# A change to a kernel

A Trainium2 kernel in raw Bass. Each change is traced through the code before it is run; then its result is given, and at the end why.

## The inputs

From the reference program:

~~~python
kernel_name = 'mk_adaln_attn_ffn_d1_seqx_r4_553b1d'
~~~

The reference program's inputs, by name, type and shape:

~~~text
x: float32 [8, 512, 256]
cond_1024: float32 [8, 256]
L0_cond_Wx: float32 [256, 256]
L0_cond_Wh: float32 [256, 256]
L0_cond_b: float32 [256]
L0_attn_A_log: float32 [64]
L0_attn_D: float32 [256]
L0_attn_C_re: float32 [256, 64]
L0_attn_C_im: float32 [256, 64]
L0_attn_log_dt: float32 [256]
L0_cond2_W_f: float32 [256, 256]
L0_cond2_b_f: float32 [256]
L0_cond2_W_i: float32 [256, 256]
L0_cond2_b_i: float32 [256]
L0_cond2_W_h: float32 [256, 256]
L0_cond2_b_h: float32 [256]
L0_ffn_router_w: float32 [256, 16]
L0_ffn_router_b: float32 [16]
L0_ffn_w_gate: float32 [16, 256, 352]
L0_ffn_w_up: float32 [16, 256, 352]
L0_ffn_w_down: float32 [16, 352, 256]
L0_ffn_sw_gate: float32 [256, 352]
L0_ffn_sw_up: float32 [256, 352]
L0_ffn_sw_down: float32 [352, 256]
~~~

## The kernel

This version passes the check below. Parts that the changes do not touch are left out, as marked.

~~~python
from contextlib import ExitStack
import concourse.bass as bass
from concourse import mybir
F32 = mybir.dt.float32
I32 = mybir.dt.int32
BF16 = mybir.dt.bfloat16
F32R = mybir.dt.float32r
ACT = mybir.ActivationFunctionType
ALU = mybir.AluOpType
AX = mybir.AxisListType
P = 128
B, S, D = 8, 512, 256
C = D // P
TB = S // P
R = B * TB
Q = 32
J = P // Q
W = D // J
FILL = 256
G = 8
NST = 64
NH = NST // Q
NG = D // J
CG = 4
NCH = NG // CG
F = 352
FT = [(0, 128), (128, 128), (256, 96)]
NE, K = 16, 2
CAP = int(-(-1.25 * B * S * K // NE))
CT = CAP // P
HALF = CAP // 2
DX = D + 1
XG = 2 * CT * DX
EW = 2 * C * F + 3 * D
N = B * S
NOWHERE = 2 * K * N
PIECES = 8
BACK = 4
EPS = 1e-8
WARM = 8
TURNS = [[(0, t, 6, t) for t in range(4)], [(1, t, 7, t) for t in range(4)], [(c, 4, 6, c) for c in range(2)]]
FIRST = ((0, 2), (1, 3), (4, 5))
EARLY = 2
def build(nc, x_tok, x_steps, h0_rec, h0_gate, wx_d, wh_d, b_rec_d, a_bc_d, a_q_d, dt_bc_d, dt_q_d, c_q_d, d_k_d,
          gate_w, gate_b, router_w, router_b, sh_gate, sh_up, sh_down, ex_gate, ex_up, ex_down,
          ident_d, consts_d, iota_t_d, tri_d, resets_d, iota_e_d, rows_to_d, out, stage):
    k_pad = nc.dram_tensor("k_pad", [D, 2 * P], F32).ap()
    slots_in = nc.dram_tensor("slots_in", [NE * CAP, DX], F32).ap()
    results = nc.dram_tensor("results", [K * N, D], F32).ap()
    with ExitStack() as ctx:
        def sb(name, shape, dt=F32):
            return ctx.enter_context(nc.sbuf_tensor(name, shape, dt))
        def sem(name):
            return ctx.enter_context(nc.semaphore(name))
# ... lines 55 to 70 left out
        rw = sb("rw", [P, C, NE])
        rb = sb("rb", [P, NE])
        ident = sb("ident", [P, P])
        consts = sb("consts", [P, 8])
# ... lines 75 to 86 left out
        big = shared.enter_context(nc.sbuf_tensor("big", [P, R * D], F32))
        uT = big[:, :].rearrange("p (k t b) -> p k t b", k=C, b=B)
        hidT = big[:, :].rearrange("p (c r t) -> p c r t", c=C, t=P)
        tok = shared.enter_context(nc.sbuf_tensor("tok", [P, R * DX], F32))
        u_tok = tok[:, 0:R * D].rearrange("p (g j r) -> p g j r", j=J, r=R)
        hid_tok = tok[:, :].rearrange("p (r d) -> p r d", d=DX)
        mid = shared.enter_context(nc.sbuf_tensor("mid", [P, R * D], F32))
        x1T = mid[:, :].rearrange("p (c r t) -> p c r t", c=C, t=P)
        arena = shared.enter_context(nc.sbuf_tensor("arena", [P, 11776], F32))
        def part(at, shape):
            n = 1
            for s in shape:
                n *= s
            v = arena[:, at:at + n]
            if len(shape) == 2:
                return v.rearrange("p (a b) -> p a b", a=shape[0])
            if len(shape) == 3:
                return v.rearrange("p (a b c) -> p a b c", a=shape[0], b=shape[1])
            if len(shape) == 4:
                return v.rearrange("p (a b c d) -> p a b c d", a=shape[0], b=shape[1], c=shape[2])
            return v
        tp = part(0, [2, CG, J, P + NST])
        qx = part(6144, [2, CG * NH, P])
# ... lines 110 to 121 left out
        lgT = part(8000, [2, 512])
        swg = part(9100, [C, F])
        swu = part(9804, [C, F])
        swd = part(10508, [3, D])
        sact3 = mid[:, 6416:7952].rearrange("p (f t) -> p f t", f=3)
        ssil = part(8000, [2, 512])
# ... lines 128 to 136 left out
        def place(name, shape, dt=F32R):
            return ctx.enter_context(nc.sbuf_tensor(name, shape, dt))
# ... lines 139 to 154 left out
        ps = ctx.enter_context(nc.psum_tensor("ps", [P, 8, 512], F32))
# ... lines 156 to 172 left out
        s_ew = [sem("s_ew0"), sem("s_ew1")]
        s_xg = [sem("s_xg0"), sem("s_xg1")]
        block = ctx.enter_context(nc.Block())
        first = ((wx, wx_d), (tri, tri_d), (brow, b_rec_d), (wh, wh_d), (h0r, h0_rec))
        loads = ((a_q, a_q_d), (dt_q, dt_q_d), (a_bc, a_bc_d),
                 (dt_bc, dt_bc_d), (c_q, c_q_d), (d_k, d_k_d), (consts, consts_d), (iota_t, iota_t_d))
        late = ((ident, ident_d), (h0g, h0_gate), (gw, gate_w), (gb, gate_b), (rw, router_w), (rb, router_b),
                (resets, resets_d), (iota_e, iota_e_d), (rows_to, rows_to_d))
        FIRST_LOADED, LOADED, LATE = 16 * len(first), 16 * len(loads), 16 * len(late)
        def sums_at(group, t):
            return ps[:, 2 * group + t % 2, t // 2 * W:(t // 2 + 1) * W]
        def u_out(engine, copy, half, done):
            for n in range(half, 2 * C * TB, 2):
                tb, k, bq = n // (2 * C), n // 2 % C, n % 2
                engine.wait_ge(s_utr, n + 1)
                for j in range(J):
                    last = copy(u_tok[:, Q * k:Q * k + Q, j, :].rearrange("p g (b t) -> p g b t", t=TB)[:, :, 4 * bq:4 * bq + 4, tb],
                                ps[:, 2 + n % 4, :].rearrange("p (b j g) -> p j g b", b=4, j=J)[:, j])
                last.then_inc(done, 1)
        @block.sync
        def _(sp):
# ... lines 194 to 203 left out
            def ahead(i, z):
                sp.wait_ge(s_xdone, 2 * i + z + 1)
                sp.dma_start(xst[:, z], x_steps[bass.ds(2 * i + 2 + z, 1)].rearrange("o p k t b -> (o p) k t b")).then_inc(s_xs[z], 16)
# ... lines 207 to 224 left out
            def toeplitz(z, chunk):
                for g in range(CG):
                    sp.dma_start(tp[:, z, g, :, 0:P], kt[:, :, bass.ds(chunk * CG + g, 1), :].rearrange("p j o t -> p j (o t)")).then_inc(s_t0[z], 16)
            for z in range(2):
                toeplitz(z, z)
# ... lines 230 to 240 left out
            if stage == 2:
                sp.wait_ge(s_hid, 2 * B)
                sp.dma_start(out.rearrange("p r d -> p (r d)"), big[:]).then_inc(s_out, 16)
                sp.wait_ge(s_out, 16)
                return
            sp.wait_ge(s_x1, NCH)
            sp.dma_start(swg, sh_gate).then_inc(s_sw, 16)
            sp.dma_start(swu, sh_up).then_inc(s_sw, 16)
            sp.dma_start(swd, sh_down).then_inc(s_sw, 16)
            def weights(z, e):
                sp.dma_start(gate_of(ew[:, z]), ex_gate[bass.ds(e, 1)].rearrange("o p c f -> (o p) c f")).then_inc(s_ew[z], 16)
                sp.dma_start(up_of(ew[:, z]), ex_up[bass.ds(e, 1)].rearrange("o p c f -> (o p) c f")).then_inc(s_ew[z], 16)
                sp.dma_start(down_of(ew[:, z]), ex_down[bass.ds(e, 1)].rearrange("o p c f -> (o p) c f")).then_inc(s_ew[z], 16)
            def inputs(z, e):
                sp.dma_start(xg[:, z], slots_in[bass.ds(e * CAP, CAP)].rearrange("(t p) d -> p t d", p=P)).then_inc(s_xg[z], 16)
# ... lines 256 to 279 left out
        def _(pool):
# ... lines 281 to 283 left out
            def decay_args(z, chunk, done):
                d = dta_q[:, bass.ds(CG * chunk, CG), :].rearrange("p g h -> p (g h)")
                pool.tensor_tensor(qx[:, z], d.unsqueeze(2).to_broadcast([P, CG * NH, P]), iota_t[:].unsqueeze(1).to_broadcast([P, CG * NH, P]), ALU.mult).then_inc(done, 1)
            def power_args(z, chunk):
                pool.tensor_tensor(tp[:, z, :, :, P:P + NST].rearrange("p g j n -> p (g j) n"), dt_bc[:, bass.ds(CG * chunk, CG), :].rearrange("p g j -> p (g j)").unsqueeze(2).to_broadcast([P, CG * J, NST]),
                                   a_bc[:].unsqueeze(1).to_broadcast([P, CG * J, NST]), ALU.mult).then_inc(s_pa, 1)
            pool.wait_ge(s_const, LOADED)
            pool.wait_ge(s_dta, 1)
            decay_args(0, 0, s_kq)
            zeros = zero[:, 0:C * G * B].rearrange("p (k t b) -> p k t b", k=C, b=B)
            def keep(i, half):
                group = hring[:, G * half:G * half + G][:, ::-1].rearrange("p t k b -> p k t b")
                pool.wait_ge(s_zero, 1)
                pool.wait_ge(s_h, 4 * G * i + 2 * G * half + 2 * G + 2)
                pool.tensor_tensor(uT[:, :, bass.ds(i * (-2 * G) + (S - G - G * half), G), :], group, zeros, ALU.add).then_inc(s_hist, 1)
            with pool.Fori(0, NCH - 1) as i:
                keep(i, 0)
                pool.wait_ge(s_zero, 1)
                pool.wait_ge(s_kmm, i + 1)
                decay_args(0, i + 1, s_kq)
                keep(i, 1)
            with pool.Fori(NCH - 1, S // G // 2) as i:
                for half in range(2):
                    keep(i, half)
            pool.wait_ge(s_kmm, NCH)
            pool.wait_ge(s_dtm, 4)
            power_args(0, 0)
            power_args(1, 1)
            decay_args(0, 0, s_qa)
            decay_args(1, 1, s_qa)
            def conv_args(s, z):
                pool.wait_ge(s_zero, 1)
                pool.wait_ge(s_tmm, s + 1)
                power_args(z, s + 2)
                pool.wait_ge(s_zero, 1)
                pool.wait_ge(s_qmm, 2 * s + 2)
                decay_args(z, s + 2, s_qa)
            with pool.Fori(0, NCH // 2 - 1) as i:
                for z in range(2):
                    conv_args(2 * i + z, z)
            if stage == 1:
                return
            def gate_products(n, b, z):
# ... lines 327 to 329 left out
                pool.wait_ge(s_r, n + 1)
                pool.tensor_tensor(v(4), v(0), v(2), ALU.mult).then_inc(s_ap, 1)
                if started:
                    pool.wait_ge(s_zero, 1)
                    pool.wait_ge(s_cs, n - 1)
                pool.tensor_tensor(v(5), v(1), v(2), ALU.mult).then_inc(s_ip, 1)
                pool.wait_ge(s_zero, 1)
                pool.wait_ge(s_ip, n + 1)
                pool.wait_ge(s_fic, 3 * n + 3)
                pool.tensor_tensor(v(5), v(5), v(3), ALU.mult).then_inc(s_new, 1)
                if started:
                    hidden_sum(n - 2, b - 1, z)
                if started or n == 1:
                    scaled_new(n - 1, 1 - z)
            def scaled_new(n, z):
                pool.wait_ge(s_zero, 1)
                pool.wait_ge(s_q, n + 1)
                pool.wait_ge(s_new, n + 1)
                pool.tensor_tensor(gbuf[:, z, 5], gbuf[:, z, 5], gbuf[:, z, 7], ALU.mult).then_inc(s_w, 1)
            def hidden_sum(n, b, z):
                pool.wait_ge(s_zero, 1)
                pool.wait_ge(s_cs, n + 1)
                pool.tensor_tensor(hidT[:, z, bass.ds(TB * b, TB), :].rearrange("p r t -> p (r t)"), gbuf[:, z, 7], gbuf[:, z, 6], ALU.add).then_inc(s_hid, 1)
            for z in range(2):
                gate_products(z, 0, z)
# ... lines 355 to 362 left out
            def add_hidden(b):
                for c in range(C):
                    pool.wait_ge(s_hev, 2 * b + c + 1)
                    pool.tensor_tensor(xtok[:, 4 * b:4 * b + 4, c * P:(c + 1) * P], xtok[:, 4 * b:4 * b + 4, c * P:(c + 1) * P],
                                       hid_tok[:, 4 * b:4 * b + 4, c * P:(c + 1) * P], ALU.add).then_inc(s_hadd, 1)
            def early_products(b):
                for f, (f0, fw) in enumerate(FT):
                    pool.wait_ge(s_ssil, 3 * b + f + 1)
                    if b >= 1:
                        pool.wait_ge(s_sdn, b)
                    pool.tensor_tensor(sact3[0:fw, f], early_sil[0:fw, f], early_up[0:fw, f], ALU.mult).then_inc(s_sact, 1)
            early_products(0)
            for b in range(B // 2):
# ... lines 376 to 382 left out
            for k in range(K):
# ... lines 384 to 387 left out
                for r in range(R):
                    pool.indirect_dma_start(out=slots_in[:, :], out_offset=bass.IndirectOffsetOnAxis(ap=idx[:, k, r:r + 1], axis=0),
                                            in_=hid_tok[:, r, :], in_offset=None, bounds_check=NE * CAP - 1, oob_is_err=False).then_inc(s_sc, 16)
            def weights_lo(i, z, wait):
                pool.wait_ge(s_zero, 1)
                pool.wait_ge(s_whi, 2 * i + z + 1)
                if wait:
                    pool.wait_ge(s_edn, 10 * i + 5 * z - 5)
                pool.tensor_tensor(ew_lo[z][:], ew[:, z], ew_hi[:, z].bitcast(F32), ALU.subtract).then_inc(s_wlo, 1)
            def expert(i, z, first, more):
# ... lines 398 to 405 left out
                for t in range(CT):
                    pool.wait_ge(s_eev, 10 * i + 5 * z + t + 1)
                    pool.wait_ge(s_zero, 1)
                    pool.indirect_dma_start(out=results[:, :], out_offset=bass.IndirectOffsetOnAxis(ap=dest[:, z, t:t + 1], axis=0),
                                            in_=yo[:, z, t], in_offset=None, bounds_check=K * N - 1, oob_is_err=False).then_inc(s_yst[z], 16)
            pool.wait_ge(s_yz, 16 * NCH)
            weights_lo(0, 0, False)
# ... lines 413 to 416 left out
        def _(pe):
# ... lines 418 to 420 left out
            def keep_up(columns):
                nc.tensor.matmul(ps[:, 6, 0:columns], zero16[:, 0:P], zero16[:, 0:columns], start=True, stop=True)
            def kernel_sums(piece):
                half, h = piece // NH, piece % NH
                at = slice(half * P // 2, (half + 1) * P // 2)
                for j in range(CG):
                    last = nc.tensor.matmul(ps[Q * j:Q * j + J, 4, at], cblk[:, j, h], qx[:, 0, NH * j + h, at], start=piece == 0, stop=h == NH - 1,
                                            skip_group_check=True, tile_position=(0, Q * j))
                if piece == 2 * NH - 1:
                    last.then_inc(s_kmm, 1)
            def xpart(bank, t):
                for k in range(C):
                    for j in range(J):
                        nc.tensor.matmul(sums_at(bank, t)[Q * j:Q * j + B], xst[:, bank, k, t], wx[:, k, j * W:(j + 1) * W],
                                         start=t < 2 and k == 0, stop=False, skip_group_check=True, tile_position=(0, Q * j))
                for j in range(J):
                    last = nc.tensor.matmul(sums_at(bank, t)[Q * j:Q * j + B], tri[0:1, 1, 0:B], brow[:, j * W:(j + 1) * W],
                                            start=False, stop=False, skip_group_check=True, tile_position=(0, Q * j))
                return last
# ... lines 440 to 446 left out
            def steps(i, bank, more, kernel):
                for t in range(G):
                    n = bank * G + t
                    for k in range(C):
                        pe.wait_ge(s_h, 4 * G * i + 2 * n + k + 1)
                        for j in range(J):
                            last = nc.tensor.matmul(sums_at(bank, t)[Q * j:Q * j + B], hring[:, (n - 1) % (2 * G), k], wh[:, k, j * W:(j + 1) * W],
                                                    start=False, stop=True, skip_group_check=True, tile_position=(0, Q * j))
                    last.then_inc(s_sum, 1)
                    if more:
                        if t == 0:
                            pe.wait_ge(s_xs[1 - bank], 16 * i + 16 + 16 * bank)
                        last = xpart(1 - bank, t)
                        if t == G - 1:
                            last.then_inc(s_xdone, 1)
                    if kernel and 11 <= n < 11 + 2 * NH:
                        if n == 11:
                            pe.wait_ge(s_ps0, 1)
                            pe.wait_ge(s_kqe, i + 1)
                            pe.wait_ge(s_kc, i + 1)
                        kernel_sums(n - 11)
                        continue
                    keep_up(FILL if more else 512)
            IT = S // G // 2
# ... lines 471 to 490 left out
            def own_block(s, z, wait):
                pe.wait_ge(s_ust, s + 1)
                pe.wait_ge(s_pe, s + 1)
                pe.wait_ge(s_t0[z], 8 * CG * (s - z) + 16 * CG)
                for g in range(CG):
                    if wait and g % 2 == 0:
                        pe.wait_ge(s_y, 2 * s - 3 + g // 2)
                    o = (g % 2) * (P + NST)
# ... lines 499 to 505 left out
            def carried(s, z):
                pe.wait_ge(s_ps0, 1)
                pe.wait_ge(s_xc, s + 1)
                pe.wait_ge(s_qe, s + 1)
                for g in range(CG):
                    o = (g % 2) * (P + NST)
# ... lines 512 to 518 left out
            def by_time(s, z, wait):
                pe.wait_ge(s_y, 2 * s + 2)
                if wait:
                    pe.wait_ge(s_x1, s - 1)
                for g in range(CG):
                    last = nc.tensor.transpose(ps[:, 4 + z, g * P:(g + 1) * P], ysb[:, z, g], ident[:])
                last.then_inc(s_ytr, 1)
                keep_up(512)
# ... lines 527 to 543 left out
            if stage == 1:
                return
            def x1_turned(b):
                for c in range(C):
                    if b >= 4:
                        pe.wait_ge(s_hev, 2 * (b - 4) + c + 1)
                    elif b >= 1:
                        pe.wait_ge(s_x1ev, 2 * (b - 1) + c + 1)
                    for tb in range(TB):
                        last = nc.tensor.transpose(ps[:, 6 + c, tb * P:(tb + 1) * P], xtok[:, 4 * b + tb, c * P:(c + 1) * P], ident[:])
                    last.then_inc(s_x1tr, 1)
            def hid_turned(b):
                pe.wait_ge(s_hid, 2 * b + 2)
                for c in range(C):
                    if b + 3 < B:
                        pe.wait_ge(s_x1ev, 2 * (b + 3) + c + 1)
                    else:
                        pe.wait_ge(s_hev, 2 * (b - 1) + c + 1)
                    for tb in range(TB):
                        last = nc.tensor.transpose(ps[:, 6 + c, tb * P:(tb + 1) * P], hidT[:, c, 4 * b + tb, :], ident[:])
                    last.then_inc(s_htr, 1)
            pe.wait_ge(s_x1, NCH)
            x1_turned(0)
            for b in range(B):
                if b + 1 < B:
                    x1_turned(b + 1)
                pe.wait_ge(s_x1ev, 2 * b + 2)
                for z in range(2):
                    if b >= 1:
                        pe.wait_ge(s_fic, 3 * (2 * b + z) - 3)
                    for q in range(3):
                        for c in range(C):
                            last = nc.tensor.matmul(ps[:, 3 * z + q, :], gw[:, q, c, z * P:(z + 1) * P], x1T[:, c, 4 * b:4 * b + 4, :].rearrange("p r t -> p (r t)"), start=c == 0, stop=c == C - 1)
                    last.then_inc(s_gmm, 1)
                if 2 <= b < B - 1:
                    hid_turned(b - 2)
            if stage == 2:
                return
            pe.wait_ge(s_sw, 48)
            def shared_gate_up(b, f, gate, up):
                f0, fw = FT[f]
                for w, bank in ((swg, gate), (swu, up)):
                    for c in range(C):
                        last = nc.tensor.matmul(ps[0:fw, bank, :], w[:, c, f0:f0 + fw], hidT[:, c, 4 * b:4 * b + 4, :].rearrange("p r t -> p (r t)"), start=c == 0, stop=c == C - 1)
                last.then_inc(s_smm, 1)
            def shared_down(b):
                pe.wait_ge(s_sact, 3 * b + 3)
                if b >= 1:
                    pe.wait_ge(s_sacc, b)
                for tb in range(TB):
                    for f, (f0, fw) in enumerate(FT):
                        last = nc.tensor.matmul(ps[:, 4 + tb // 2, (tb % 2) * D:(tb % 2 + 1) * D], sact3[0:fw, f, tb * P:(tb + 1) * P], swd[0:fw, f], start=f == 0, stop=f == 2)
                last.then_inc(s_sdn, 1)
            pe.wait_ge(s_fic, 6 * B - 3)
            shared_gate_up(0, 0, *FIRST[0])
            hid_turned(B - 3)
            pe.wait_ge(s_fic, 6 * B)
            for f in range(1, 3):
                shared_gate_up(0, f, *FIRST[f])
            hid_turned(B - 2)
            hid_turned(B - 1)
            pe.wait_ge(s_hev, 2 * B)
            for b in range(B):
                for c in range(C):
                    last = nc.tensor.matmul(ps[Q * (b % J):Q * (b % J) + NE, 6 + b // J, :].rearrange("p (r t) -> p r t", r=TB), rw[:, c], hidT[:, c, 4 * b:4 * b + 4, :],
                                            start=c == 0, stop=c == C - 1, tile_position=(0, Q * (b % J)))
            last.then_inc(s_lg, 1)
            pe.wait_ge(s_lge, 1)
            for q in range(2):
                for tb in range(TB):
                    last = nc.tensor.transpose(ps[:, 6 + q, tb * P:(tb + 1) * P], lgT[:, q, tb * P:(tb + 1) * P], ident[:])
            last.then_inc(s_ltr, 1)
            def inputs_turned(i, z, units):
                pe.wait_ge(s_xg[z], 16 * i + 16)
                for u in units:
                    if u == 2:
                        pe.wait_ge(s_xev, 6 * i + 3 * z + 1)
                    for c, t, bank, at in TURNS[u]:
                        last = nc.tensor.transpose(ps[:, bank, at * P:(at + 1) * P], xg[:, z, t, c * P:(c + 1) * P], ident[:])
                    last.then_inc(s_xtr, 1)
            def shared_next(b, f):
                nf = 3 * b + f
                if nf - 2 < 3 * EARLY:
                    pe.wait_ge(s_ssil, nf - 1)
                else:
                    pe.wait_ge(s_sact, nf - 1)
                shared_gate_up(b, f, nf % 2, 2 + nf % 2)
            for b in range(B):
                if b >= 1:
                    shared_next(b, 1)
                    shared_next(b, 2)
                if b == 1:
                    pe.wait_ge(s_cnt, 1)
                    for h in range(2):
                        last = nc.tensor.matmul(ps[:, 6 + h, :], tri[:, h], rt[:, 9], start=True, stop=True)
                    last.then_inc(s_rank, 1)
                if b + 1 < B:
                    shared_next(b + 1, 0)
                if b == 0:
                    pe.wait_ge(s_ssil, 3)
                if b == B - 1:
                    inputs_turned(0, 0, (0, 1))
                shared_down(b)
            def expert(i, z, first, more):
                pe.wait_ge(s_xev, 6 * i + 3 * z + 3)
                pe.wait_ge(s_wlo, 2 * i + z + 1)
                for m in range(6):
                    hf, f = m // 3, m % 3
                    f0, fw = FT[f]
# ... lines 653 to 662 left out
                for t in range(CT):
                    pe.wait_ge(s_elo, 12 * i + 6 * z + (3 if (t + 1) * P <= HALF else 6))
                    if not (first and t < 2):
                        pe.wait_ge(s_eev, 10 * i + 5 * z + t - 1)
# ... lines 667 to 681 left out
        def _(act):
            act.preload_act_table(ACT.Tanh)
            act.wait_ge(s_const, LOADED)
            nc.scalar.activation(a_bc[:], a_bc[:], ACT.Exp).then_inc(s_dtm, 1)
            nc.scalar.activation(a_q[:], a_q[:], ACT.Exp).then_inc(s_dtm, 1)
            nc.scalar.activation(dt_bc[:], dt_bc[:], ACT.Exp).then_inc(s_dtm, 1)
            nc.scalar.activation(dt_q[:], dt_q[:], ACT.Exp).then_inc(s_dtm, 1)
            act.wait_ge(s_dta, 1)
            nc.scalar.activation(lam[:], dta_q[:], ACT.Exp, scale=-float(P)).then_inc(s_lam, 1)
            def steps(i, kernel):
                for n in range(2 * G):
                    if n % G == 0:
                        act.wait_ge(s_hist, 2 * i + n // G + 1)
                    for k in range(C):
                        act.wait_ge(s_zt, 4 * G * i + 2 * n + k + 1)
                        nc.scalar.activation(hring[:, n, k], zt[:, n % 2, k * Q:k * Q + B], ACT.Tanh).then_inc(s_h, 1)
                    if kernel and 2 <= n < 2 + CG * NH:
                        if n == 2:
                            act.wait_ge(s_kq, i + 1)
                        last = nc.scalar.activation(qx[:, 0, n - 2], qx[:, 0, n - 2], ACT.Exp, scale=-1.0)
                        if n == 1 + CG * NH:
                            last.then_inc(s_kqe, 1)
            with act.Fori(0, NCH) as i:
                steps(i, True)
            with act.Fori(NCH, S // G // 2) as i:
                steps(i, False)
            u_out(act, lambda to, v: nc.scalar.activation(to, v, ACT.Copy), 1, s_uea)
            def powers(s, z):
                act.wait_ge(s_pa, s + 1)
                nc.scalar.activation(tp[:, z, :, :, P:P + NST], tp[:, z, :, :, P:P + NST], ACT.Exp, scale=consts[:, 4:5]).then_inc(s_pe, 1)
            def decays(s, z):
                act.wait_ge(s_qa, s + 1)
                nc.scalar.activation(qx[:, z], qx[:, z], ACT.Exp, scale=-1.0).then_inc(s_qe, 1)
            def sums_out(s, z, hb, wait):
                if wait and hb == 0:
                    act.wait_ge(s_ytr, s - 1)
                act.wait_ge(s_qmm, 2 * s + hb + 1)
                nc.scalar.activation(ysb[:, z, 2 * hb:2 * hb + 2], ps[:, 2 * z + hb, 0:2 * (P + NST)].rearrange("p (g t) -> p g t", g=2)[:, :, 0:P], ACT.Copy).then_inc(s_y, 1)
            for z in range(2):
                powers(z, z)
                decays(z, z)
            for s in range(2):
                sums_out(s, s, 0, False)
                powers(s + 2, s)
                sums_out(s, s, 1, False)
                decays(s + 2, s)
            with act.Fori(1, NCH // 2 - 1) as i:
                for z in range(2):
                    sums_out(2 * i + z, z, 0, True)
                    powers(2 * i + z + 2, z)
# ... lines 732 to 739 left out
            def x1_out(b):
                for c in range(C):
                    act.wait_ge(s_zero, 1)
                    act.wait_ge(s_x1tr, 2 * b + c + 1)
                    nc.scalar.activation(x1T[:, c, bass.ds(TB * b, TB), :], ps[:, 6 + c, :].rearrange("p (r t) -> p r t", r=TB), ACT.Copy).then_inc(s_x1ev, 1)
            def gates(n, z, wait):
                act.wait_ge(s_gmm, n + 1)
                if wait:
                    act.wait_ge(s_new, n - 1)
                for q, function in enumerate((ACT.Sigmoid, ACT.Sigmoid, ACT.Identity)):
                    nc.scalar.activation(gbuf[:, z, q if q < 2 else 3], ps[:, 3 * z + q, :], function, bias=gb[:, q, z:z + 1]).then_inc(s_fic, 1)
            def hid_out(b):
                for c in range(C):
                    act.wait_ge(s_zero, 1)
                    act.wait_ge(s_htr, 2 * b + c + 1)
                    nc.scalar.activation(hid_tok[:, bass.ds(TB * b, TB), c * P:(c + 1) * P], ps[:, 6 + c, :].rearrange("p (r d) -> p r d", r=TB), ACT.Copy).then_inc(s_hev, 1)
            x1_out(0)
            x1_out(1)
            for z in range(2):
                gates(z, z, False)
            x1_out(2)
            for z in range(2):
                gates(2 + z, z, True)
            with act.Fori(2, B - 1) as b:
                x1_out(b + 1)
                for z in range(2):
                    gates(2 * b + z, z, True)
                hid_out(b - 2)
            for z in range(2):
                gates(2 * B - 2 + z, z, True)
            hid_out(B - 3)
            if stage == 2:
                return
            def shared_silu(nf):
                fw = FT[nf % 3][1]
                act.wait_ge(s_smm, nf + 1)
                if nf >= 3 * EARLY:
                    act.wait_ge(s_sact, nf - 1)
                    nc.scalar.activation(ssil[0:fw, nf % 2], ps[0:fw, nf % 2, :], ACT.Silu).then_inc(s_ssil, 1)
                    return
                if nf >= 3:
                    act.wait_ge(s_sact, nf - 2)
                gate, up = FIRST[nf] if nf < 3 else (nf % 2, 2 + nf % 2)
                nc.scalar.activation(early_sil[0:fw, nf % 3], ps[0:fw, gate, :], ACT.Silu)
                nc.scalar.activation(early_up[0:fw, nf % 3], ps[0:fw, up, :], ACT.Copy).then_inc(s_ssil, 1)
            for nf in range(3):
                shared_silu(nf)
            hid_out(B - 2)
            hid_out(B - 1)
            act.wait_ge(s_lg, 1)
            act.wait_ge(s_hid, 2 * B)
            nc.scalar.activation(lgT, ps[:, 6:8, :], ACT.Copy).then_inc(s_lge, 1)
            act.wait_ge(s_z, 1)
            nc.scalar.activation(rt[:, 1], rt[:, 1], ACT.Exp).then_inc(s_e, 1)
            act.preload_act_table(ACT.Silu)
            def weights_hi(i, z, parts):
                if 0 in parts:
                    act.wait_ge(s_ew[z], 48 * i + 48)
                for p in parts:
                    at = (gate_of, up_of, down_of)[p]
                    last = nc.scalar.activation(at(ew_hi[:, z]), at(ew[:, z]), ACT.Copy)
                if 2 in parts:
                    last.then_inc(s_whi, 1)
            def inputs_hi(i, z, units):
                for u in units:
                    act.wait_ge(s_xtr, 6 * i + 3 * z + u + 1)
                    c, t, bank, at = TURNS[u][0]
                    n = len(TURNS[u])
                    if u < 2:
                        ins = nc.scalar.activation(xgT_hi[:, u, 0:n * P], ps[:, bank, 0:n * P], ACT.Copy)
                    else:
                        ins = nc.scalar.activation(xgT_hi[:, :, t * P:(t + 1) * P], ps[:, bank, at * P:(at + n) * P].rearrange("p (c t) -> p c t", c=C), ACT.Copy)
                    ins.then_inc(s_xhi, 1)
            def expert(i, z, first, more):
                def product_hi(m):
                    hf, f = m // 3, m % 3
                    fw = FT[f][1]
                    act.wait_ge(s_eact, 12 * i + 6 * z + m + 1)
                    nc.scalar.activation(eact_hi[0:fw, f, hf * HALF:(hf + 1) * HALF], eprod[0:fw, m % 2], ACT.Copy).then_inc(s_ehi, 1)
                def results_out(t):
                    act.wait_ge(s_edn, 10 * i + 5 * z + t + 1)
                    if t == 0 and not isinstance(i, int) or t == 0 and i > 0:
                        act.wait_ge(s_yst[z], 16 * CT * i)
                    nc.scalar.activation(yo[:, z, t], ps[:, 4 + (z + t) % 2, 0:D], ACT.Copy).then_inc(s_eev, 1)
                for m in range(6):
                    fw = FT[m % 3][1]
                    act.wait_ge(s_emm, 12 * i + 6 * z + m + 1)
                    if not (first and m < 2):
                        act.wait_ge(s_eact, 12 * i + 6 * z + m - 1)
                    nc.scalar.activation(esil[0:fw, m % 2], ps[0:fw, m % 2, 0:HALF], ACT.Silu).then_inc(s_esil, 1)
                    if m >= 1:
                        product_hi(m - 1)
                    if more and 1 <= m <= 3:
                        weights_hi(i + z, 1 - z, (m - 1,))
                product_hi(5)
                if more:
                    inputs_hi(i + z, 1 - z, (0, 1))
                for t in range(CT):
                    results_out(t)
                    if more and t == 2:
                        inputs_hi(i + z, 1 - z, (2,))
            for nf in range(3, 3 * B):
                if nf == 3 * B - 2:
                    act.wait_ge(s_sc, 16 * R * K)
                    weights_hi(0, 0, (0, 1, 2))
                shared_silu(nf)
            inputs_hi(0, 0, (0, 1, 2))
            for z in range(2):
                expert(0, z, z == 0, True)
            with act.Fori(1, NE // 2 - 1) as i:
                for z in range(2):
# ... lines 851 to 854 left out
        def _(dve):
            chain = [0]
            def link(ins):
                ins.then_inc(s_c, 1)
                chain[0] = chain[0] + 1
                dve.wait_ge(s_c, chain[0])
# ... lines 861 to 865 left out
            dve.wait_ge(s_dtm, 4)
            nc.vector.tensor_tensor(dta_q[:], dt_q[:].unsqueeze(2).to_broadcast([P, NG, NH]), a_q[:].unsqueeze(1).to_broadcast([P, NG, NH]), ALU.mult).then_inc(s_dta, 1)
            def kernel_states(i):
                c = c_q[:, bass.ds(CG * i, CG), :].rearrange("p g h -> p (g h)")
                nc.vector.tensor_tensor(cblk.rearrange("p g h j -> p (g h) j"), c.unsqueeze(2).to_broadcast([P, CG * NH, J]), consts[:, 0:J].unsqueeze(1).to_broadcast([P, CG * NH, J]), ALU.mult).then_inc(s_kc, 1)
            def kernel_out(i):
                dve.wait_ge(s_kmm, i + 1)
                dve.wait_ge(s_kst, 16 * CG * i + 16)
                nc.vector.tensor_scalar(ksb[:, 1:P], ps[:, 4, 1:P], 1.0, None, ALU.mult)
                nc.vector.tensor_tensor(ksb[:, 0:1], ps[:, 4, 0:1], d_k[:, bass.ds(i, 1)], ALU.add).then_inc(s_kev, 1)
            IT = S // G // 2
            def turn(i, n):
                dve.wait_ge(s_sum, 2 * G * i + n + 1)
                bank, t = n // G, n % G
                for k in range(C):
                    nc.vector.transpose(zt[:, n % 2, k * Q:(k + 1) * Q], sums_at(bank, t)[:, k * Q:(k + 1) * Q]).then_inc(s_zt, 1)
            def steps(i, kernel):
                for n in range(2 * G):
                    turn(i, n)
                    if kernel and n == 4:
                        kernel_states(i)
                    if kernel and n == 15:
                        kernel_out(i)
# ... lines 889 to 893 left out
            def states(z, chunk):
                nc.vector.tensor_scalar(ust[:, z].rearrange("p g j r -> p (g j r)"), u_tok[:, bass.ds(CG * chunk, CG)].rearrange("p g j r -> p (g j r)"), 1.0, None, ALU.mult).then_inc(s_ust, 1)
            def carry(chunk, z):
                dve.wait_ge(s_tmm, chunk + 1)
# ... lines 898 to 906 left out
                cv = c_q[:, bass.ds(CG * chunk, CG), :].rearrange("p g h -> p (g h)").unsqueeze(2).unsqueeze(3).to_broadcast([P, CG * NH, B, TB - 1])
                nc.vector.tensor_tensor(xc[:, z].rearrange("p n (b t) -> p n b t", t=TB)[:, :, :, 1:TB], sv[:, :, :, 0:TB - 1], cv, ALU.mult).then_inc(s_xc, 1)
            def add_x(chunk, z):
                dve.wait_ge(s_ytr, chunk + 1)
                for j in range(J):
                    xv = xtok[:, :, bass.ds(NG * j + CG * chunk, CG)].rearrange("p r g -> p g r")
                    last = nc.vector.tensor_tensor(xv, ps[:, 4 + z, :].rearrange("p (g j r) -> p j g r", g=CG, j=J)[:, j], xv, ALU.add)
                last.then_inc(s_x1, 1)
# ... lines 915 to 917 left out
            PER = 5
# ... lines 919 to 940 left out
            def sums(n, z):
                dve.wait_ge(s_w, n + 1)
                nc.vector.tensor_tensor_scan(gbuf[:, z, 7], gbuf[:, z, 5], zeros, 0.0, ALU.add, ALU.add).then_inc(s_cs, 1)
            def divide(n, z):
                v = lambda m: gbuf[:, z, m]
                dve.wait_ge(s_fic, 3 * n + 2)
                link(nc.vector.scalar_tensor_tensor(v(2), v(0), EPS, v(1), ALU.add, ALU.add))
                nc.vector.reciprocal(v(2), v(2)).then_inc(s_r, 1)
            def products(n, b, z):
                v = lambda m: gbuf[:, z, m]
                dve.wait_ge(s_ap, n + 1)
                link(nc.vector.tensor_scalar(v(4), v(4), EPS, None, ALU.add))
                nc.vector.tensor_tensor_scan(v(7)[:, ::-1], v(4)[:, ::-1], zeros, 1.0, ALU.mult, ALU.add).then_inc(s_q, 1)
                nc.vector.tensor_tensor_scan(v(6), v(4), zeros, h0g[:, z, bass.ds(b, 1)], ALU.mult, ALU.add)
            base = chain[0]
# ... lines 956 to 971 left out
            def shared_sum(b):
                dve.wait_ge(s_sdn, b + 1)
                dve.wait_ge(s_hadd, 2 * b + 2)
                for q in range(2):
                    last = nc.vector.tensor_tensor(xtok[:, 4 * b + 2 * q:4 * b + 2 * q + 2, :], ps[:, 4 + q, :].rearrange("p (r d) -> p r d", r=2), xtok[:, 4 * b + 2 * q:4 * b + 2 * q + 2, :], ALU.add)
                last.then_inc(s_sacc, 1)
            v = lambda m: rt[:, m].rearrange("p (r e) -> p r e", e=NE)
            row = lambda m: sm[:, m]
            wide = lambda m: sm[:, m].unsqueeze(2).to_broadcast([P, R, NE])
            each = lambda a: a.unsqueeze(1).to_broadcast([P, R, NE])
            dve.wait_ge(s_ltr, 1)
            for q in range(2):
                for tb in range(TB):
                    last = nc.vector.tensor_tensor(v(0).rearrange("p (b t) e -> p b t e", t=TB)[:, J * q:J * q + J, tb], ps[:, 6 + q, tb * P:(tb + 1) * P].rearrange("p (j e) -> p j e", j=J)[:, :, 0:NE],
                                                   rb[:].unsqueeze(1).to_broadcast([P, J, NE]), ALU.add)
            link(last)
            link(nc.vector.tensor_reduce(row(0), v(0), AX.X, ALU.max))
            nc.vector.tensor_tensor(v(1), v(0), wide(0), ALU.subtract).then_inc(s_z, 1)
            dve.wait_ge(s_e, 1)
            link(nc.vector.tensor_reduce(row(1), v(1), AX.X, ALU.add))
            link(nc.vector.reciprocal(row(2), row(1)))
            link(nc.vector.tensor_tensor(v(2), v(1), wide(2), ALU.mult))
            for k in range(K):
# ... lines 995 to 1022 left out
                link(nc.vector.tensor_tensor(row(15), row(14), row(13), ALU.add))
                last = nc.vector.tensor_copy(idx[:, k], row(15))
            last.then_inc(s_idx, 1)
            for b in range(1, B):
                if b >= EARLY:
                    for f, (f0, fw) in enumerate(FT):
                        nf = 3 * b + f
                        dve.wait_ge(s_ssil, nf + 1)
                        dve.wait_ge(s_sdn, b)
                        nc.vector.tensor_tensor(sact3[0:fw, f], ssil[0:fw, nf % 2], ps[0:fw, 2 + nf % 2, :], ALU.mult).then_inc(s_sact, 1)
                if b < B - 1:
                    shared_sum(b)
            def inputs_lo(i, z):
                for u, tiles in enumerate(TURNS):
                    dve.wait_ge(s_xhi, 6 * i + 3 * z + u + 1)
                    c, t, bank, at = tiles[0]
                    n = len(tiles)
                    if u < 2:
                        ins = nc.vector.tensor_tensor(xgT_lo[:, u, 0:n * P], ps[:, bank, 0:n * P], xgT_hi[:, u, 0:n * P].bitcast(F32), ALU.subtract)
                    else:
                        ins = nc.vector.tensor_tensor(xgT_lo[:, :, t * P:(t + 1) * P], ps[:, bank, at * P:(at + n) * P].rearrange("p (c t) -> p c t", c=C),
                                                      xgT_hi[:, :, t * P:(t + 1) * P].bitcast(F32), ALU.subtract)
                    ins.then_inc(s_xev, 1)
            def expert(i, z, first, more):
                def product_lo(m):
                    hf, f = m // 3, m % 3
                    fw = FT[f][1]
                    dve.wait_ge(s_ehi, 12 * i + 6 * z + m + 1)
                    at = slice(hf * HALF, (hf + 1) * HALF)
                    nc.vector.tensor_tensor(eact_lo[0:fw, f, at], eprod[0:fw, m % 2], eact_hi[0:fw, f, at].bitcast(F32), ALU.subtract).then_inc(s_elo, 1)
                for m in range(6):
                    fw = FT[m % 3][1]
                    dve.wait_ge(s_esil, 12 * i + 6 * z + m + 1)
                    if not (first and m < 2):
                        dve.wait_ge(s_elo, 12 * i + 6 * z + m - 1)
                    nc.vector.tensor_tensor(eprod[0:fw, m % 2], esil[0:fw, m % 2], ps[0:fw, 2 + m % 2, 0:HALF], ALU.mult).then_inc(s_eact, 1)
                    if m >= 1:
                        product_lo(m - 1)
# ... lines 1061 to 1072 left out
            for g in range(R // BACK):
                dve.wait_ge(s_back[g], 16 * K)
                for k in range(K):
                    for r in range(BACK * g, BACK * g + BACK):
                        if k >= 1:
                            dve.wait_ge(s_comb, K * BACK * g + (k - 1) * BACK + r % BACK + 1)
                        nc.vector.scalar_tensor_tensor(xtok[:, r], back[k][:, r], wt[:, k, r:r + 1], xtok[:, r], ALU.mult, ALU.add).then_inc(s_comb, 1)
STAGE = 0
def kernel(x, cond_1024, L0_cond_Wx, L0_cond_Wh, L0_cond_b, L0_attn_A_log, L0_attn_D, L0_attn_C_re, L0_attn_C_im,
# ... lines 1082 to 1088 left out
    def rows(w):
        return np.asarray(w).reshape(C, P, -1).transpose(1, 0, 2)
    def rec(w):
        return np.asarray(w).reshape(J, C, Q, -1).transpose(0, 2, 1, 3).reshape(P, C, -1)
    def down(w):
        w = np.asarray(w)
        w = np.concatenate([w, np.zeros((3 * P - F, D), f32)])
        return w.reshape(3, P, D).transpose(1, 0, 2)
# ... lines 1097 to 1101 left out
    consts = np.zeros((P, 8), f32)
# ... lines 1103 to 1108 left out
    arrays = {
# ... lines 1110 to 1117 left out
        "a_q": np.tile(a_log.reshape(NH, Q).T, (J, 1)),
# ... lines 1119 to 1142 left out
    args = [nc.dram_tensor(n, a.shape, mybir.dt.from_np(a.dtype), kind="ExternalInput").ap() for n, a in arrays.items()]
    out = nc.dram_tensor("out", [P, R, D], F32, kind="ExternalOutput").ap()
# ... lines 1145 to 1150 left out
~~~

## The check

Each version is built for the chip and then run in the instruction-level simulator with its race detector on. The run must end, and the outputs must be finite and agree with the reference within bounds. A version can fail by a data race, a semaphore race, a deadlock, NaN or inf, wrong values, a read of memory that it has not written, or a refusal by the build. The simulator fills memory that was never written with NaN and refuses most reads of bytes that still belong to an earlier tile.

## Change 1, to the kernel above

~~~diff
--- before.py
+++ after.py
@@ -39,7 +39,6 @@
 EPS = 1e-8
 WARM = 8
 TURNS = [[(0, t, 6, t) for t in range(4)], [(1, t, 7, t) for t in range(4)], [(c, 4, 6, c) for c in range(2)]]
-FIRST = ((0, 2), (1, 3), (4, 5))
 EARLY = 2
 def build(nc, x_tok, x_steps, h0_rec, h0_gate, wx_d, wh_d, b_rec_d, a_bc_d, a_q_d, dt_bc_d, dt_q_d, c_q_d, d_k_d,
           gate_w, gate_b, router_w, router_b, sh_gate, sh_up, sh_down, ex_gate, ex_up, ex_down,
@@ -179,6 +178,9 @@
         late = ((ident, ident_d), (h0g, h0_gate), (gw, gate_w), (gb, gate_b), (rw, router_w), (rb, router_b),
                 (resets, resets_d), (iota_e, iota_e_d), (rows_to, rows_to_d))
         FIRST_LOADED, LOADED, LATE = 16 * len(first), 16 * len(loads), 16 * len(late)
+        def shared_banks(nf):
+            pair = nf if nf < 2 else (nf + 1) % 2
+            return pair, 2 + pair
         def sums_at(group, t):
             return ps[:, 2 * group + t % 2, t // 2 * W:(t // 2 + 1) * W]
         def u_out(engine, copy, half, done):
@@ -302,15 +304,17 @@
                 pool.wait_ge(s_kmm, i + 1)
                 decay_args(0, i + 1, s_kq)
                 keep(i, 1)
-            with pool.Fori(NCH - 1, S // G // 2) as i:
-                for half in range(2):
-                    keep(i, half)
+            for half in range(2):
+                keep(NCH - 1, half)
             pool.wait_ge(s_kmm, NCH)
             pool.wait_ge(s_dtm, 4)
             power_args(0, 0)
             power_args(1, 1)
             decay_args(0, 0, s_qa)
             decay_args(1, 1, s_qa)
+            with pool.Fori(NCH, S // G // 2) as i:
+                for half in range(2):
+                    keep(i, half)
             def conv_args(s, z):
                 pool.wait_ge(s_zero, 1)
                 pool.wait_ge(s_tmm, s + 1)
@@ -565,10 +569,12 @@
             pe.wait_ge(s_x1, NCH)
             x1_turned(0)
             for b in range(B):
-                if b + 1 < B:
+                if 1 <= b < B - 1:
                     x1_turned(b + 1)
                 pe.wait_ge(s_x1ev, 2 * b + 2)
                 for z in range(2):
+                    if b == 0 and z == 1:
+                        x1_turned(1)
                     if b >= 1:
                         pe.wait_ge(s_fic, 3 * (2 * b + z) - 3)
                     for q in range(3):
@@ -580,9 +586,9 @@
             if stage == 2:
                 return
             pe.wait_ge(s_sw, 48)
-            def shared_gate_up(b, f, gate, up):
+            def shared_gate_up(b, f):
                 f0, fw = FT[f]
-                for w, bank in ((swg, gate), (swu, up)):
+                for w, bank in zip((swg, swu), shared_banks(3 * b + f)):
                     for c in range(C):
                         last = nc.tensor.matmul(ps[0:fw, bank, :], w[:, c, f0:f0 + fw], hidT[:, c, 4 * b:4 * b + 4, :].rearrange("p r t -> p (r t)"), start=c == 0, stop=c == C - 1)
                 last.then_inc(s_smm, 1)
@@ -595,24 +601,31 @@
                         last = nc.tensor.matmul(ps[:, 4 + tb // 2, (tb % 2) * D:(tb % 2 + 1) * D], sact3[0:fw, f, tb * P:(tb + 1) * P], swd[0:fw, f], start=f == 0, stop=f == 2)
                 last.then_inc(s_sdn, 1)
             pe.wait_ge(s_fic, 6 * B - 3)
-            shared_gate_up(0, 0, *FIRST[0])
+            shared_gate_up(0, 0)
             hid_turned(B - 3)
             pe.wait_ge(s_fic, 6 * B)
-            for f in range(1, 3):
-                shared_gate_up(0, f, *FIRST[f])
+            shared_gate_up(0, 1)
+            def logits(b):
+                for c in range(C):
+                    last = nc.tensor.matmul(ps[Q * (b % J):Q * (b % J) + NE, 4 + b // J, :].rearrange("p (r t) -> p r t", r=TB), rw[:, c], hidT[:, c, 4 * b:4 * b + 4, :],
+                                            start=c == 0, stop=c == C - 1, tile_position=(0, Q * (b % J)))
+                return last
+            for b in range(B - 2):
+                logits(b)
             hid_turned(B - 2)
-            hid_turned(B - 1)
-            pe.wait_ge(s_hev, 2 * B)
-            for b in range(B):
-                for c in range(C):
-                    last = nc.tensor.matmul(ps[Q * (b % J):Q * (b % J) + NE, 6 + b // J, :].rearrange("p (r t) -> p r t", r=TB), rw[:, c], hidT[:, c, 4 * b:4 * b + 4, :],
-                                            start=c == 0, stop=c == C - 1, tile_position=(0, Q * (b % J)))
+            pe.wait_ge(s_hid, 2 * B)
+            for b in range(B - 2, B):
+                last = logits(b)
             last.then_inc(s_lg, 1)
             pe.wait_ge(s_lge, 1)
+            pe.wait_ge(s_ssil, 1)
             for q in range(2):
                 for tb in range(TB):
-                    last = nc.tensor.transpose(ps[:, 6 + q, tb * P:(tb + 1) * P], lgT[:, q, tb * P:(tb + 1) * P], ident[:])
+                    last = nc.tensor.transpose(ps[:, 2 * q, tb * P:(tb + 1) * P], lgT[:, q, tb * P:(tb + 1) * P], ident[:])
             last.then_inc(s_ltr, 1)
+            hid_turned(B - 1)
+            pe.wait_ge(s_ssil, 2)
+            shared_gate_up(0, 2)
             def inputs_turned(i, z, units):
                 pe.wait_ge(s_xg[z], 16 * i + 16)
                 for u in units:
@@ -623,24 +636,25 @@
                     last.then_inc(s_xtr, 1)
             def shared_next(b, f):
                 nf = 3 * b + f
-                if nf - 2 < 3 * EARLY:
+                if nf == 3:
+                    pe.wait_ge(s_z, 1)
+                elif nf - 2 < 3 * EARLY:
                     pe.wait_ge(s_ssil, nf - 1)
                 else:
                     pe.wait_ge(s_sact, nf - 1)
-                shared_gate_up(b, f, nf % 2, 2 + nf % 2)
+                shared_gate_up(b, f)
             for b in range(B):
                 if b >= 1:
                     shared_next(b, 1)
                     shared_next(b, 2)
                 if b == 1:
                     pe.wait_ge(s_cnt, 1)
+                    pe.wait_ge(s_hev, 2 * B)
                     for h in range(2):
                         last = nc.tensor.matmul(ps[:, 6 + h, :], tri[:, h], rt[:, 9], start=True, stop=True)
                     last.then_inc(s_rank, 1)
                 if b + 1 < B:
                     shared_next(b + 1, 0)
-                if b == 0:
-                    pe.wait_ge(s_ssil, 3)
                 if b == B - 1:
                     inputs_turned(0, 0, (0, 1))
                 shared_down(b)
@@ -688,7 +702,7 @@
             nc.scalar.activation(dt_q[:], dt_q[:], ACT.Exp).then_inc(s_dtm, 1)
             act.wait_ge(s_dta, 1)
             nc.scalar.activation(lam[:], dta_q[:], ACT.Exp, scale=-float(P)).then_inc(s_lam, 1)
-            def steps(i, kernel):
+            def steps(i, kernel, conv=False):
                 for n in range(2 * G):
                     if n % G == 0:
                         act.wait_ge(s_hist, 2 * i + n // G + 1)
@@ -701,10 +715,24 @@
                         last = nc.scalar.activation(qx[:, 0, n - 2], qx[:, 0, n - 2], ACT.Exp, scale=-1.0)
                         if n == 1 + CG * NH:
                             last.then_inc(s_kqe, 1)
+                    if conv:
+                        first_args(n)
             with act.Fori(0, NCH) as i:
                 steps(i, True)
-            with act.Fori(NCH, S // G // 2) as i:
+            def first_args(n):
+                z, decay, g = n // (2 * CG), n // CG % 2, n % CG
+                if n == 0:
+                    act.wait_ge(s_pa, 2)
+                    act.wait_ge(s_qa, 2)
+                if decay:
+                    last = nc.scalar.activation(qx[:, z, NH * g:NH * g + NH], qx[:, z, NH * g:NH * g + NH], ACT.Exp, scale=-1.0)
+                else:
+                    last = nc.scalar.activation(tp[:, z, g, :, P:P + NST], tp[:, z, g, :, P:P + NST], ACT.Exp, scale=consts[:, 4:5])
+                if g == CG - 1:
+                    last.then_inc(s_qe if decay else s_pe, 1)
+            with act.Fori(NCH, S // G // 2 - 1) as i:
                 steps(i, False)
+            steps(S // G // 2 - 1, False, True)
             u_out(act, lambda to, v: nc.scalar.activation(to, v, ACT.Copy), 1, s_uea)
             def powers(s, z):
                 act.wait_ge(s_pa, s + 1)
@@ -717,9 +745,6 @@
                     act.wait_ge(s_ytr, s - 1)
                 act.wait_ge(s_qmm, 2 * s + hb + 1)
                 nc.scalar.activation(ysb[:, z, 2 * hb:2 * hb + 2], ps[:, 2 * z + hb, 0:2 * (P + NST)].rearrange("p (g t) -> p g t", g=2)[:, :, 0:P], ACT.Copy).then_inc(s_y, 1)
-            for z in range(2):
-                powers(z, z)
-                decays(z, z)
             for s in range(2):
                 sums_out(s, s, 0, False)
                 powers(s + 2, s)
@@ -754,9 +779,9 @@
                     act.wait_ge(s_htr, 2 * b + c + 1)
                     nc.scalar.activation(hid_tok[:, bass.ds(TB * b, TB), c * P:(c + 1) * P], ps[:, 6 + c, :].rearrange("p (r d) -> p r d", r=TB), ACT.Copy).then_inc(s_hev, 1)
             x1_out(0)
+            gates(0, 0, False)
             x1_out(1)
-            for z in range(2):
-                gates(z, z, False)
+            gates(1, 1, False)
             x1_out(2)
             for z in range(2):
                 gates(2 + z, z, True)
@@ -773,22 +798,22 @@
             def shared_silu(nf):
                 fw = FT[nf % 3][1]
                 act.wait_ge(s_smm, nf + 1)
+                gate, up = shared_banks(nf)
                 if nf >= 3 * EARLY:
                     act.wait_ge(s_sact, nf - 1)
-                    nc.scalar.activation(ssil[0:fw, nf % 2], ps[0:fw, nf % 2, :], ACT.Silu).then_inc(s_ssil, 1)
+                    nc.scalar.activation(ssil[0:fw, nf % 2], ps[0:fw, gate, :], ACT.Silu).then_inc(s_ssil, 1)
                     return
                 if nf >= 3:
                     act.wait_ge(s_sact, nf - 2)
-                gate, up = FIRST[nf] if nf < 3 else (nf % 2, 2 + nf % 2)
                 nc.scalar.activation(early_sil[0:fw, nf % 3], ps[0:fw, gate, :], ACT.Silu)
                 nc.scalar.activation(early_up[0:fw, nf % 3], ps[0:fw, up, :], ACT.Copy).then_inc(s_ssil, 1)
-            for nf in range(3):
+            for nf in range(2):
                 shared_silu(nf)
             hid_out(B - 2)
-            hid_out(B - 1)
             act.wait_ge(s_lg, 1)
             act.wait_ge(s_hid, 2 * B)
-            nc.scalar.activation(lgT, ps[:, 6:8, :], ACT.Copy).then_inc(s_lge, 1)
+            nc.scalar.activation(lgT, ps[:, 4:6, :], ACT.Copy).then_inc(s_lge, 1)
+            hid_out(B - 1)
             act.wait_ge(s_z, 1)
             nc.scalar.activation(rt[:, 1], rt[:, 1], ACT.Exp).then_inc(s_e, 1)
             act.preload_act_table(ACT.Silu)
@@ -838,7 +863,7 @@
                     results_out(t)
                     if more and t == 2:
                         inputs_hi(i + z, 1 - z, (2,))
-            for nf in range(3, 3 * B):
+            for nf in range(2, 3 * B):
                 if nf == 3 * B - 2:
                     act.wait_ge(s_sc, 16 * R * K)
                     weights_hi(0, 0, (0, 1, 2))
@@ -982,7 +1007,7 @@
             dve.wait_ge(s_ltr, 1)
             for q in range(2):
                 for tb in range(TB):
-                    last = nc.vector.tensor_tensor(v(0).rearrange("p (b t) e -> p b t e", t=TB)[:, J * q:J * q + J, tb], ps[:, 6 + q, tb * P:(tb + 1) * P].rearrange("p (j e) -> p j e", j=J)[:, :, 0:NE],
+                    last = nc.vector.tensor_tensor(v(0).rearrange("p (b t) e -> p b t e", t=TB)[:, J * q:J * q + J, tb], ps[:, 2 * q, tb * P:(tb + 1) * P].rearrange("p (j e) -> p j e", j=J)[:, :, 0:NE],
                                                    rb[:].unsqueeze(1).to_broadcast([P, J, NE]), ALU.add)
             link(last)
             link(nc.vector.tensor_reduce(row(0), v(0), AX.X, ALU.max))
@@ -1029,7 +1054,7 @@
                         nf = 3 * b + f
                         dve.wait_ge(s_ssil, nf + 1)
                         dve.wait_ge(s_sdn, b)
-                        nc.vector.tensor_tensor(sact3[0:fw, f], ssil[0:fw, nf % 2], ps[0:fw, 2 + nf % 2, :], ALU.mult).then_inc(s_sact, 1)
+                        nc.vector.tensor_tensor(sact3[0:fw, f], ssil[0:fw, nf % 2], ps[0:fw, shared_banks(nf)[1], :], ALU.mult).then_inc(s_sact, 1)
                 if b < B - 1:
                     shared_sum(b)
             def inputs_lo(i, z):
~~~

### Trace

1. The diff, hunk by hunk.
 - `FIRST` goes; `shared_banks(nf)` gives (gate, up) PSUM banks.
 - Pool: `keep(NCH-1, half)` is unrolled; `power_args`/`decay_args` for chunks 0 and 1 move ahead of the keeps for i = 16..31 (uT, hring, tp, qx, s_hist, s_pa, s_qa).
 - PE: `x1_turned(1)` moves between the two gate groups of b = 0.
 - PE: logits move to banks 4, 5, their transposes to banks 0, 2; `hid_turned(B-1)` and `shared_gate_up(0, 2)` come after them.
 - PE: nf 3 waits s_z; the rank matmuls wait s_hev; the s_ssil 3 wait before `shared_down(0)` goes.
 - Activation queue: `first_args(n)` in step group 31 replaces the first `powers`/`decays`; `gates(0)` precedes `x1_out(1)`; `shared_silu(2)` and `hid_out(B-1)` come later; lgT reads banks 4:6.
 - DVE: reads banks 0, 2 for logits and `shared_banks(nf)[1]` for up.

2. Constants: NG = 64, NCH = 16, NH = 2, S // G // 2 = 32, `CG * NH` = 8. Pool keeps were 0..14 in the first loop and 15..31 in the second; now they are 0..14, 15 unrolled, 16..31. The s_hist order and total are unchanged. The static uT start for i = 15 is -240 + 504 = 264 or 256, in range.

3. Can Pool's earlier argument block deadlock the recurrence? `keep(15, 1)` needs s_h = 480 + 16 + 18 = 514, the end of group 15. `pool.wait_ge(s_kmm, NCH)` needs `kernel_sums(3)` of group 15, at n = 14. PE issues that on s_kqe 16 and s_kc 16, both produced in group 15. None needs a keep of group 16. The activation queue waits s_hist 33 and 34 in group 16. The initial increment is not printed. Group 0 asks for 1 and 2, and `keep(0, 0)` needs s_h 18, so at least one initial increment exists. Even with just one, `keep(15, 1)` gives 33, and `keep(16, 0)`, which needs only s_h 530 after n = 7, gives 34 before n = 8. Either way Pool reaches that keep without waiting on later work, so this is only a delay.

4. Are qx and tp free that early? `decay_args(0, 0, s_qa)` rewrites qx[:, 0] after s_kmm 16, set by the last kernel matmul that reads it; the in-place Exp preceded that through s_kqe. The tensor engine page of the Trainium skill says matmuls complete in program order, so the final increment covers the earlier reads. qx[:, 1] and the tp columns 128..191 have no printed recurrence use. Toeplitz DMA writes columns 0..127, disjoint. Arena aliases in lines 110-121 are left out; whether one is live during groups 16..31 cannot be read here.

5. `first_args`: n 0..3 gives z 0, power, g 0..3; 4..7 z 0 decay; 8..11 z 1 power; 12..15 z 1 decay. The slice `NH * g:NH * g + NH` covers 0:2 through 6:8, all eight rows. `tp[:, z, g, :, P:P + NST]` covers all four g. Increments at n = 3, 7, 11, 15 give s_pe 2 and s_qe 2, the totals of the removed loop. The waits s_pa 2 and s_qa 2 stand at n = 0; Pool meets them before its loop for i = 16, while this wait is in group 31. The name `first_args` is bound before `steps(31, False, True)` is called, and earlier calls have `conv` false. ScalarE is strict FIFO per that same page, so the last increment of each four follows the others. Later `powers(2, 0)` waits s_pa 3, matching `conv_args(0, 0)`.

6. Gate start. PE: `x1_turned(0)`, s_x1ev 2, group z = 0 gives s_gmm 1, then `x1_turned(1)` waits s_x1ev 1, 2 and gives s_x1tr 4, then group 1. Activations: `x1_out(0)`, `gates(0)` on s_gmm 1, `x1_out(1)` on s_x1tr 3, 4, `gates(1)` on s_gmm 2. No cycle. At b = 1, `x1_turned(2)` waits s_x1ev 3, 4; at b = 6, `x1_turned(7)`; at b = 7 none. Every b is turned once.

7. Banks by nf: 0 (0,2), 1 (1,3), 2 (1,3), 3 (0,2), 4 (1,3), 5 (0,2), 6 (1,3), up to 22 (1,3), 23 (0,2). nf 0 writes after s_fic 45, when gates 14 in banks 0..2 is done; nf 1 writes after 48, when banks 3..5 are free. nf 2 reuses nf 1's pair after `pe.wait_ge(s_ssil, 2)`. nf 4 waits s_ssil 3, so nf 2 was read. nf 5 waits 4 for nf 3; nf 6 waits 5 for nf 4; nf 8 waits s_sact 7 for nf 6; nf 23 waits 22 for nf 21. Each wait names the previous user.

8. Does the swapped parity hurt the first expert, whose m = 0 takes banks 0, 2? Part of `expert` is left out, but PE has already passed `pe.wait_ge(s_sact, 3 * b + 3)` = 24 in `shared_down(7)`. DVE's product 23 waits s_ssil 24, so both readers are finished.

9. Logits. b = 0..5 read hidT after `hid_turned(5)` waited s_hid 12, which covers b through 5; b = 6, 7 follow `pe.wait_ge(s_hid, 2 * B)`. Banks 4, 5 were released by s_fic 48. Each b owns one 32-partition quadrant, so `start` on c = 0 clears only its own bits. The copy of `ps[:, 4:6, :]` also reads partitions 16..31 of each quadrant: unwritten? The z = 1 gate matmuls filled all 128 partitions and 512 columns of both banks, so those bytes are finite, and DVE discards them with `[:, :, 0:NE]`.

10. Transposes into banks 0, 2: nf 0's readers are done at s_ssil 1, whose increment sits on the up Copy after the Silu. lgT is ready at s_lge. DVE reads after s_ltr. nf 3 overwrites after s_z, set by the subtract that follows `link(last)` and the linked max, hence after the bank reads. Meanwhile PE touches only banks 6, 7, 1 and 3.

11. Deadlock around the reorder. Activations: nf 0, nf 1, `hid_out(6)`, s_lg, lgT, `hid_out(7)`, s_z, Exp, nf 2. PE: logits, s_lge, transposes, `hid_turned(7)` on s_hev 13, 14 from `hid_out(6)`, nf 2 on s_ssil 2, nf 3 on s_z. s_z needs only s_ltr. Pool stops at s_ssil 3 in `early_products(0)`, after all hidden sums, so s_hid 16 stands. `shared_down(0)` then gets s_sact 3. No cycle.

12. The removed s_ssil 3 wait guarded banks 4, 5 when nf 2 lived there. Their last reader is now the lgT copy, closed by `pe.wait_ge(s_lge, 1)`. Rank matmuls overwrite banks 6, 7 after `pe.wait_ge(s_hev, 2 * B)`, when `hid_out(7)` has read them. `add_hidden` waits s_hev itself. The scatter's waits in lines 384-387 and the index chain are partly left out; the printed rank matmuls carry the s_hev wait.

13. ssil and lgT share 8000: ssil is first written at nf 6, after s_smm 7, and PE's lgT transposes precede that. lgT keeps `act.wait_ge(s_hid, 2 * B)`.

14. Weighing. No printed fault was found. The riskiest new access is nf 3 over the transposed logits in banks 0 and 2, closed by `pe.wait_ge(s_z, 1)`. What remains is an unseen arena alias under the early tp/qx writes, which would be a data race. The forecast is a pass.

Verdict before the run: it passes the check (chance of passing: 87 in 100).

### Result

The version passed the check.

## Why change 1 passed

A near version deadlocked:

~~~text
DeadlockException: Deadlock detected!
simulate(): machine quiescent with 42 timeline(s) still parked — deadlock:
  core 0 I-2557: parked on SemWait { wait: SyncWait { sync_type: semaphore, id: 115, ant_name: Some("s_h"), wait_mode: sem_ge_imm, wait_value: Some(997), wait_reg: None }, receive_overhead_ns: 29 }
  core 0 I-5155: parked on SemWait { wait: SyncWait { sync_type: semaphore, id: 122, ant_name: Some("s_pa"), wait_mode: sem_ge_imm, wait_value: Some(2), wait_reg: None }, receive_overhead_ns: 4 }
[cut]
~~~

From that version to this one:

~~~diff
--- before.py
+++ after.py
@@ -305,7 +305,6 @@
                 decay_args(0, i + 1, s_kq)
                 keep(i, 1)
-            with pool.Fori(NCH - 1, S // G // 2) as i:
-                for half in range(2):
-                    keep(i, half)
+            for half in range(2):
+                keep(NCH - 1, half)
             pool.wait_ge(s_kmm, NCH)
             pool.wait_ge(s_dtm, 4)
@@ -314,4 +313,7 @@
             decay_args(0, 0, s_qa)
             decay_args(1, 1, s_qa)
+            with pool.Fori(NCH, S // G // 2) as i:
+                for half in range(2):
+                    keep(i, half)
             def conv_args(s, z):
                 pool.wait_ge(s_zero, 1)
~~~

The riskiest place is the Activation queue's last step group. There `first_args(0)` runs `act.wait_ge(s_pa, 2)` in the middle of the recurrence. The passing version issues `power_args(0, 0)` and `power_args(1, 1)` before `with pool.Fori(NCH, S // G // 2) as i:`, and they need only s_kmm 16 and s_dtm 4, both met by the end of group 15.

The near version ran keeps 15 to 31 first. `keep(31, 0)` waits s_h 992 + 16 + 2 = 1010. The Activation queue finishes both Tanh of n = 0 in group 31, then stops at s_pa 2, which only Pool's later `power_args` can raise.

The message fits. I-5155 waits for s_pa 2. I-2557 waits for s_h 997 = 992 + 4 + 0 + 1, likely PE's wait at n = 2, k = 0, which needs the Tanh of n = 1. Pool's own parked wait is in the cut part; s_h 1010 is likely. The rule comes from the code and the message: the two in-order queues wait on each other in a cycle.

On a chip. No chip run of this version is shown, and a pass in the simulator leaves that open.

The trace in hindsight. The forecast was right. Step 5 decided it: "Pool meets them before its loop for i = 16, while this wait is in group 31" is the fact that the near version lacked. Step 3 supports it, with 514, 530, 33 and 34 recounting correctly, and shows that the new block cannot itself stall the recurrence. The bank and semaphore values of steps 6 to 12 also recount. 

Steps 4, 8 and 12 rested partly on left-out lines: the arena aliases, part of `expert`, and the scatter waits with the index chain. The pass, with the race detector on, settles the alias doubt and the others for the simulator only. The near version's deadlock was not named as such in the trace.

To carry over. When an engine's setup wait is moved into a loop that another engine's loop paces, check that the increments it needs are issued before that other engine reaches a wait which depends on work behind the moved wait in its queue.
